# A change to a kernel

A Trainium2 kernel in raw Bass. Each change is traced through the code before it is run; then its result is given, and at the end why.

## The inputs

From the reference program:

~~~python
kernel_name = 'mk_prb_d1_jaxref_r8_c63ea5'
~~~

The reference program's inputs, by name, type and shape:

~~~text
L0_attn_x: float32 [4, 1024, 128]
L0_attn_W_attn: float32 [128, 384]
L0_attn_b_attn: float32 [384]
L0_attn_W_proj: float32 [128, 128]
L0_attn_b_proj: float32 [128]
L0_attn_score_gain: float32 []
L0_ffn_gate_w: float32 [128, 8]
L0_ffn_gate_b: float32 [8]
L0_ffn_w1: float32 [8, 128, 256]
L0_ffn_b1: float32 [8, 256]
L0_ffn_w2: float32 [8, 128, 256]
L0_ffn_b2: float32 [8, 256]
L0_ffn_wg: float32 [8, 256, 256]
L0_ffn_bg: float32 [8, 256]
L0_ffn_w3: float32 [8, 256, 128]
L0_ffn_b3: float32 [8, 128]
~~~

## The kernel

This version passes the check below. Parts that the changes do not touch are left out, as marked.

~~~python
from contextlib import ExitStack
import concourse.bass as bass
from concourse import mybir
F32 = mybir.dt.float32
BF16 = mybir.dt.bfloat16
I32 = mybir.dt.int32
ALU = mybir.AluOpType
ACT = mybir.ActivationFunctionType
AX = mybir.AxisListType.X
P = 128
LN_EPS = 1e-5
SMALL = 1e-6
HUGE = 1e30
HALF = 512
TERMS_Q = (0, 0, 1, 1, 0, 2)
TERMS_K = (0, 1, 0, 1, 2, 0)
VW = 10
SUM_R, SUM_U = 8, 9
def wait(engine, semaphore, value):
    if isinstance(value, int) and value <= 0:
        return
    engine.wait_ge(semaphore, value)
def layer_kernel(nc, x, w_attn, b_attn, w_proj, b_proj, score_gain, gate_w, gate_b,
                 w1, b1, w2, b2, wg, bg, w3, b3, out):
    B, T, C = x.shape
    E, _, F = w1.shape
    H = 16
    D = C // H
    N = B * T
    NT = N // P
    TB = T // P
    assert C == P and D == 8 and F == 2 * P
    TOPK = 2
    NX = -(-(N * TOPK + E * (P - 1)) // P)
    NX += NX % 2
    NQ = B * H // 4
    CH = T // HALF
    STEPS = [(c, j) for c in range(CH) for j in range(TB) if P * j < HALF * (c + 1)]
    NS = len(STEPS)
    NH = 2 * NS
    LOW = [max(0, P * j - HALF * c) for c, j in STEPS]
    DIAG = [P * j >= HALF * c for c, j in STEPS]
    ND = 2 * sum(DIAG)
    masks_to = lambda y: y // NH * ND + sum(DIAG[z // 2] for z in range(y % NH + 1))
    PIECES, MCOLS = [], TB - 1
# ... lines 46 to 58 left out
            short.remove(fits[0])
            PIECES.append([a, fits[0]])
    MCOLS += (TB - 1) // 2
    NP = len(PIECES)
    ENDS = [max(k for k in range(NS) if STEPS[k][0] == c) for c in range(CH)]
    LAST = [2 * max(k for k in range(NS) if STEPS[k][0] == c) + 1 for c in range(CH)]
    PIECE_AT = [m * 2 * NH // NP for m in range(NP)]
    PIECE_ACT = {4, 11, 18, 25}
    R_POOL = {6, 9, 12, 15, 17, 21, 23}
    RLAG, AVLAG = 2, 4
    NU, NR, NW, NSLOT = 8, 4, 4, 3
    LN_STEPS, ROUTE_M, ROUTE_EXP, ROUTE_STEPS = 9, 12, 13, 49
    NB, NW = 6, 4
    ctx = ExitStack()
    with ctx:
        def sb(name, shape, dt=F32):
            return ctx.enter_context(nc.sbuf_tensor(name, shape, dt))
        def sem(name):
            return ctx.enter_context(nc.semaphore(name))
        def dram(name, shape, dt=F32):
            return nc.dram_tensor(name, shape, dt, kind="Internal").ap()
# ... lines 80 to 116 left out
        bank = [ctx.enter_context(nc.psum_tensor(f"bank{i}", [P, 2, HALF], F32)) for i in range(4)]
# ... lines 118 to 126 left out
        part_a, part_v = sem("part_rounded"), sem("part_rest")
        part_out, v_out = sem("parts_stored"), sem("v_stored")
        route, r_mm, r_exp = sem("route"), sem("route_mm"), sem("route_exp")
        z_out, xs_out = sem("xs_zeroed"), sem("xs_scattered")
        qk_in = [sem("quad_in0"), sem("quad_in1")]
        s_ready, u_ready, w_done, w_mask = sem("scores_ready"), sem("u_ready"), sem("w_done"), sem("w_masked")
        r_ready = [sem(f"r_ready{i}") for i in range(NR)]
        r_used, u_used = sem("r_used"), sem("u_used")
        acc_ev = sem("acc_evacuated")
        y_out = [sem("sums_stored0"), sem("sums_stored1")]
        p_ready, p_used = sem("piece_ready"), sem("piece_used")
        fx = [sem("ffn_x_in0"), sem("ffn_x_in1")]
        fy = [sem("ffn_y_out0"), sem("ffn_y_out1")]
        f = {n: sem("ffn_" + n) for n in
             ("tx", "cx", "mx", "bx", "z", "tz", "cz", "mg", "bg", "sl", "ts", "cs", "my", "by")}
        m_row = sem("piece_sums_by_row")
        fin_in, fin_v, ms_t, rec_out = sem("final_in"), sem("final_vec"), sem("ms_transposed"), sem("rec_stored")
# ... lines 144 to 146 left out
        def tmp(name, shape, dt=F32):
            return phase.enter_context(nc.sbuf_tensor(name, shape, dt))
# ... lines 149 to 164 left out
        rce = tmp("rce", [P, 4, E])
        phase.close()
        QS = [tmp(f"QS{i}", [P, 2, T], BF16) for i in range(2)]
        KS = [tmp(f"KS{i}", [P, 4, T], BF16) for i in range(2)]
        VS = [tmp(f"VS{i}", [P, TB, 4, VW]) for i in range(2)]
        U = [tmp(f"U{i}", [P, 2, HALF]) for i in range(NU)]
        R = [tmp(f"R{i}", [P, 2, HALF]) for i in range(NR)]
        W = [tmp(f"W{i}", [P, 2, HALF]) for i in range(NW)]
        yq = [tmp(f"yq{i}", [P, CH, HALF]) for i in range(2)]
        junk_a, junk_v = tmp("junk_a", [P, HALF], BF16), tmp("junk_v", [P, HALF], BF16)
        phase.close()
        xt = [tmp(f"xt{i}", [P, C]) for i in range(2)]
        xT = [tmp(f"xT{i}", [P, C]) for i in range(2)]
        xb = [tmp(f"xb{i}", [P, 2 * F]) for i in range(2)]
        zb = [tmp(f"zb{i}", [P, F]) for i in range(2)]
        zT = [tmp(f"zT{i}", [P, 2, P]) for i in range(2)]
# ... lines 181 to 193 left out
        out_v = out.rearrange("b (t p) c -> p (b t) c", p=P)
        row = lambda v: v.rearrange("(a n) -> a n", a=1)
        acc_q = acc_d.rearrange("(q g) r t -> q g r t", g=4)
        qk_q = qk_d.rearrange("s (q hh r d) part t -> s q r part d hh t", hh=2, r=2, d=D)
        def rows_of(ap, n):
            return ap.to_broadcast([P, n])
        block = ctx.enter_context(nc.Block())
        @block.sync
        def _(sp):
            for b in range(B):
                sp.dma_start(x_t[:, b * TB:(b + 1) * TB, :], x_v[:, b * TB:(b + 1) * TB, :]).then_inc(x_in, 16)
            sp.dma_start(wa[:, :], w_attn).then_inc(w_in, 16)
            sp.dma_start(wgate[:, :], gate_w).then_inc(w_in, 16)
# ... lines 207 to 228 left out
            for e in range(E):
# ... lines 230 to 236 left out
                sp.dma_start(b3s[:, e, :], rows_of(b3[e:e + 1], C)).then_inc(w_ffn, 16)
            def load_quad(q, par):
                for r in range(2):
                    for k in range(len(TERMS_Q)):
                        rows = slice(64 * r + D * k, 64 * r + D * (k + 1))
                        sp.dma_start(QS[par][rows, :, :], qk_q[0, q, r, TERMS_Q[k]]).then_inc(qk_in[par], 16)
                        sp.dma_start(KS[par][rows, r::2, :], qk_q[1, q, r, TERMS_K[k]]).then_inc(qk_in[par], 16)
                sp.dma_start(VS[par][:, :, :, :].rearrange("p t g n -> p t (g n)"), v_d[q]).then_inc(qk_in[par], 16)
            def store_quad(q, i, par):
                sp.wait_ge(acc_ev, (q + 1) * CH)
                for g in range(4):
                    sp.dma_start(acc_q[q, g], yq[par][32 * g:32 * g + VW, :, :].rearrange("p c n -> p (c n)"),
                                 ).then_inc(y_out[par], 16)
# ... lines 250 to 255 left out
            with sp.Fori(0, NQ // 2 - 1) as i:
                for par in range(2):
                    store_quad(i * 2 + par, i, par)
                    sp.wait_ge(u_used, (i * 2 + (par + 1)) * NH)
                    load_quad(i * 2 + (par + 2), par)
            for par in range(2):
                store_quad(NQ - 2 + par, NQ // 2 - 1, par)
            for par in range(2):
                sp.wait_ge(y_out[par], 16 * 4 * NQ // 2)
            sp.wait_ge(xs_out, 16 * 2 * NT)
            sp.wait_ge(p_used, NP * NQ)
            xs_t = xs_d.rearrange("(k p) c -> k p c", p=P)
            def ffn_sp(i, par):
                wait(sp, f["tx"], i - 1)
                sp.dma_start(xt[par][:, :], xs_t[i]).then_inc(fx[par], 16)
            for i in range(2):
                ffn_sp(i, i)
# ... lines 273 to 297 left out
        def _(pool):
            pool.memset(ident[:, :], 0.0).then_inc(c_pool, 1)
            pool.memset(tri[:, :], 0.0).then_inc(c_pool, 1)
            pool.memset(ones[:, :], 1.0).then_inc(c_pool, 1)
            pool.wait_ge(c_pool, 3)
            pool.affine_select(out=ident[:, :], in_=ident[:, :], compare_op=ALU.not_equal, fill=1.0, base=0,
                               pattern=[[-1, P]], channel_multiplier=1).then_inc(c_pool, 1)
            pool.affine_select(out=tri[:, :], in_=ones[:, :], compare_op=ALU.is_gt, fill=0.0, base=0,
                               pattern=[[1, P]], channel_multiplier=-1).then_inc(c_pool, 1)
            pool.affine_select(out=causal[:, :], in_=ones[:, :], compare_op=ALU.is_ge, fill=0.0, base=0,
                               pattern=[[1, P]], channel_multiplier=-1).then_inc(c_pool, 1)
            pool.iota(iota8[:, :], [[1, E]], base=-E, channel_multiplier=0,
                      allow_small_or_imprecise_dtypes=True).then_inc(c_pool, 1)
            pool.iota(iota_t[:, :], [[P, NT]], base=0, channel_multiplier=0,
                      allow_small_or_imprecise_dtypes=True).then_inc(c_pool, 1)
            pool.iota(iota_x[:, :], [[1, NX]], base=0, channel_multiplier=0,
                      allow_small_or_imprecise_dtypes=True).then_inc(c_pool, 1)
            pool.wait_ge(c_pool, 9)
            pool.wait_ge(z_out, 16 * 8)
            pool.wait_ge(route, ROUTE_STEPS)
            for k in range(TOPK):
                for t in range(NT):
                    pool.indirect_dma_start(xs_d, bass.IndirectOffsetOnAxis(pos[:, k, t:t + 1], 0),
                                            xn[:, t, :], None).then_inc(xs_out, 16)
            def attention_pool(i, first, drain):
                for x in range(2 * NH):
                    if not drain and DIAG[x % NH // 2]:
                        pool.wait_ge(w_done, i * (2 * NH) + (x + 1))
                        pool.tensor_tensor(W[x % NW][:, :, 0:P], W[x % NW][:, :, 0:P],
                                           causal[:, :].unsqueeze(1).to_broadcast([P, 2, P]),
                                           ALU.mult).then_inc(w_mask, 1)
                    y = x - 1
                    if (y < 0 and first) or (y >= 0 and drain) or y % NH not in R_POOL:
                        continue
                    w = HALF - LOW[y % NH // 2]
                    if DIAG[y % NH // 2]:
                        pool.wait_ge(w_mask, i * (2 * ND) + masks_to(y))
                    else:
                        pool.wait_ge(w_done, i * (2 * NH) + (y + 1))
                    wait(pool, r_used, i * (2 * NH) + (y - NR + 1))
                    pool.tensor_tensor(R[y % NR][:, :, 0:w], W[y % NW][:, :, 0:w], W[y % NW][:, :, 0:w],
                                       ALU.mult).then_inc(r_ready[y % NR], 1)
            attention_pool(0, True, False)
            with pool.Fori(1, NQ // 2) as i:
                attention_pool(i, False, False)
            attention_pool(NQ // 2, False, True)
            for par in range(2):
                pool.wait_ge(fy[par], 16 * NX // 2)
            for t in range(NT):
                for k in range(TOPK):
                    pool.indirect_dma_start(gat[:, k, t, :], None, ys_d,
                                            bass.IndirectOffsetOnAxis(pos[:, k, t:t + 1], 0)).then_inc(gathered, 16)
        @block.scalar
        def _(act):
# ... lines 352 to 358 left out
            with act.Fori(0, B) as b:
                act.wait_ge(ln_v, (b + 1) * LN_STEPS)
                wait(act, tr_done, b)
                act.copy(xnb[:, :, :], xn[:, bass.ts(b, TB), :]).then_inc(xnb_ready, 1)
                act.wait_ge(tr_done, b + 1)
# ... lines 364 to 368 left out
                act.activation(qf[:, 1, :], bank[2][:, :, :].rearrange("p a n -> p (a n)"), ACT.Identity,
                               bias=bq[:, 1:2], accum_out=ksum[:, 0:1]).then_inc(qk_f, 1)
                for n in range(3):
                    for s in range(2):
                        if n == 0 and s == 0:
                            act.wait_ge(qk_f, b * 2 + 1)
                            wait(act, part_out, b * 32)
                        if n == 0 and s == 1:
                            act.wait_ge(k_c, b * 2 + 2)
                        if n:
                            act.wait_ge(part_v, b * 4 + (2 * n - 1 + s))
                        act.copy(parts[:, s, n, :], rest[:, s, :] if n else qf[:, s, :]).then_inc(part_a, 1)
            act.wait_ge(route, ROUTE_EXP)
            act.activation(rs[:, 5, :], rs[:, 4, :], ACT.Exp).then_inc(r_exp, 1)
            def attention_act(i, first, drain):
                for x in range(2 * NH):
                    par, h = divmod(x, NH)
                    if not drain:
                        w = HALF - LOW[h // 2]
                        act.wait_ge(s_ready, i * (2 * NH) + (x + 1))
                        wait(act, u_used, i * (2 * NH) + (x - NU + 1))
                        act.activation(U[x % NU][:, :, 0:w], bank[x % NSLOT][:, :, 0:w], ACT.Relu).then_inc(u_ready, 1)
                    z = x - AVLAG - 1
                    if z % NH in LAST and not ((z < 0 and first) or (z >= 0 and drain)):
                        q = i * 2 + z // NH
                        act.wait_ge(u_used, i * (2 * NH) + (z + 1))
                        if not (isinstance(q, int) and q < 2):
                            act.wait_ge(y_out[z // NH % 2], 64 * (i + z // NH // 2))
                        act.copy(yq[z // NH % 2][:, STEPS[z % NH // 2][0], :], bank[3][:, 0, :]).then_inc(acc_ev, 1)
                    y = x - RLAG
                    if not ((y < 0 and first) or (y >= 0 and drain)) and y % NH not in R_POOL:
                        w = HALF - LOW[y % NH // 2]
                        if DIAG[y % NH // 2]:
                            act.wait_ge(w_mask, i * (2 * ND) + masks_to(y))
                        else:
                            act.wait_ge(w_done, i * (2 * NH) + (y + 1))
                        wait(act, r_used, i * (2 * NH) + (y - NR + 1))
                        act.activation(R[y % NR][:, :, 0:w], W[y % NW][:, :, 0:w], ACT.Square,
                                       ).then_inc(r_ready[y % NR], 1)
                    for m in range(NP):
                        if not drain and (PIECE_AT[m] + 1) // 2 == h and m in PIECE_ACT:
                            q = i * 2 + par
                            act.wait_ge(p_ready, q * NP + (m + 1))
                            at = 0
                            for g, n, k, w, col in PIECES[m]:
                                last = act.activation(junk_a[:, at:at + w], bank[3][:, 1, at:at + w], ACT.Relu,
                                                      accum_out=msum_at(q, g, col))
                                at += w
                            last.then_inc(p_used, 1)
            def msum_at(q, g, col):
                return msum[:, q, g, col:col + 1] if isinstance(q, int) else msum[:, bass.ds(q, 1), g, col]
            attention_act(0, True, False)
            with act.Fori(1, NQ // 2) as i:
                attention_act(i, False, False)
            attention_act(NQ // 2, False, True)
            act.wait_ge(p_used, NP * NQ)
            for par in range(2):
                act.wait_ge(y_out[par], 16 * 4 * NQ // 2)
            ys_t = ys_d.rearrange("(k p) c -> k p c", p=P)
            def ffn_act(i, par, lo, hi):
                o = 1 - par
                if lo >= 6:
                    act.wait_ge(f["by"], i - 5)
                    act.dma_start(ys_t[i - 6], yb[par][:, :]).then_inc(fy[par], 16)
                if lo >= 0 and hi > 0:
                    act.wait_ge(f["tx"], i + 1)
                    wait(act, f["mx"], i - 1)
                    act.copy(xT[par][:, :], bank[0][:, 0, 0:P]).then_inc(f["cx"], 1)
                if lo >= 2 and hi > -2:
                    act.wait_ge(f["tz"], i - 1)
                    wait(act, f["mg"], i - 3)
                    act.copy(zT[par][:, :, :].rearrange("p a n -> p (a n)"), bank[1][:, 0, 0:F]).then_inc(f["cz"], 1)
                if lo >= 3 and hi > -3:
                    act.wait_ge(f["bg"], i - 2)
                    wait(act, f["ts"], i - 4)
                    act.activation(sg[o][:, :], gb[o][:, :], ACT.Silu).then_inc(f["sl"], 1)
                if lo >= 4 and hi > -4:
                    act.wait_ge(f["ts"], i - 3)
                    wait(act, f["my"], i - 5)
                    act.copy(sT[par][:, :, :].rearrange("p a n -> p (a n)"), bank[2][:, 0, 0:F]).then_inc(f["cs"], 1)
            for i in range(6):
# ... lines 450 to 456 left out
        def _(pe):
# ... lines 458 to 460 left out
            with pe.Fori(0, B) as b:
                pe.wait_ge(xnb_ready, b + 1)
                wait(pe, v_ev, b * 1)
                for t in range(TB):
                    last = pe.transpose(flat[0][:, t * P:(t + 1) * P], xnb[:, t, :], ident[:, :])
# ... lines 466 to 481 left out
            m_all = rt[4][:, :, :].rearrange("p t e -> p (t e)")
            pe.matmul(bank[3][:, 0, 0:NT * E], tri[:, :], m_all, start=True, stop=True).then_inc(r_mm, 1)
            pe.matmul(bank[3][:, 1, 0:NT * E], ones[:, :], m_all, start=True, stop=True).then_inc(r_mm, 1)
            def attention_pe(i, first, drain):
                for x in range(2 * NH):
                    par, h = divmod(x, NH)
                    def pieces(at_half):
                        for m in range(NP):
                            if not drain and PIECE_AT[m] == 2 * h + at_half:
                                wait(pe, p_used, (i * 2 + par) * NP + m)
                                at = 0
                                for g, n, k, w, _ in PIECES[m]:
                                    last = pe.matmul(bank[3][:, 1, at:at + w], QS[par][:, g // 2, P * n:P * (n + 1)],
                                                     KS[par][:, g, k:k + w], start=True, stop=True)
                                    at += w
                                last.then_inc(p_ready, 1)
                    if not drain:
                        c, j = STEPS[h // 2]
                        lo, p = LOW[h // 2], h % 2
                        if h == 0:
                            pe.wait_ge(qk_in[par], (i + 1) * (16 * 25))
                        wait(pe, w_done, i * (2 * NH) + (x - NSLOT + 1))
                        for r in range(2):
                            last = pe.matmul(bank[x % NSLOT][:, r, 0:HALF - lo], KS[par][:, 2 * p + r, P * j:P * (j + 1)],
                                             QS[par][:, p, HALF * c + lo:HALF * (c + 1)], start=True, stop=True)
                        last.then_inc(s_ready, 1)
                    pieces(0)
                    y, z = x - AVLAG, x - AVLAG - 1
                    has_r = not ((y < 0 and first) or (y >= 0 and drain))
                    has_u = not ((z < 0 and first) or (z >= 0 and drain))
                    if has_r:
                        pe.wait_ge(r_ready[y % NR], i * (2 * NH // NR) + (y // NR + 1))
                    if has_u:
                        average(z, U[z % NU], True).then_inc(u_used, 1)
                    if has_r:
                        if STEPS[y % NH // 2][1] == 0 and y % 2 == 0:
                            wait(pe, acc_ev, i * (2 * CH) + (y // NH * CH + STEPS[y % NH // 2][0]))
                        average(y, R[y % NR], False).then_inc(r_used, 1)
                    pieces(1)
            def average(y, src, of_u):
                c, j = STEPS[y % NH // 2]
                lo = LOW[y % NH // 2]
                for r in range(2):
                    g = y % 2 * 2 + r
                    last = pe.matmul(bank[3][32 * g:32 * g + VW, 0, lo:HALF],
                                     usel[:, :] if of_u else VS[y // NH % 2][:, j, g, :], src[:, r, 0:HALF - lo],
                                     start=(j == 0 and not of_u), stop=(y % NH // 2 in ENDS and of_u),
                                     skip_group_check=True)
                return last
            pe.wait_ge(part_a, 6 * B)
            pe.wait_ge(route, ROUTE_STEPS)
            attention_pe(0, True, False)
            with pe.Fori(1, NQ // 2) as i:
                attention_pe(i, False, False)
            attention_pe(NQ // 2, False, True)
            pe.wait_ge(p_used, NP * NQ)
            pe.wait_ge(w_ffn, 16 * 8 * E)
            def expert(k):
                return pe.value_load(te[0:1, k:k + 1] if isinstance(k, int) else te[0:1, bass.ds(k, 1)],
                                     min_val=0, max_val=E - 1)
            def ffn_pe(i, t, par, lo, hi):
                o = 1 - par
                if hi > 0:
                    pe.wait_ge(fx[par], (t + 1) * 16)
                    wait(pe, f["cx"], i)
                    pe.transpose(bank[0][:, 0, 0:P], xt[par][:, :], ident[:, :]).then_inc(f["tx"], 1)
                if lo >= 1 and hi > -1:
                    e = expert(i - 1)
                    pe.wait_ge(f["cx"], i)
                    wait(pe, f["bx"], i - 1)
                    pe.matmul(bank[0][:, 1, :], xT[o][:, :], w12[:, bass.ds(e, 1), :].rearrange("p a n -> p (a n)"),
                              start=True, stop=True).then_inc(f["mx"], 1)
                if lo >= 2 and hi > -2:
                    pe.wait_ge(f["z"], i - 1)
                    wait(pe, f["cz"], i - 2)
                    for k in range(2):
                        last = pe.transpose(bank[1][:, 0, k * P:(k + 1) * P], zb[par][:, k * P:(k + 1) * P], ident[:, :])
                    last.then_inc(f["tz"], 1)
                if lo >= 3 and hi > -3:
                    e = expert(i - 3)
                    pe.wait_ge(f["cz"], i - 2)
                    wait(pe, f["bg"], i - 3)
                    for k in range(2):
                        last = pe.matmul(bank[1][:, 1, 0:F], zT[o][:, k, :],
# ... lines 566 to 568 left out
                if lo >= 4 and hi > -4:
                    pe.wait_ge(f["sl"], i - 3)
                    wait(pe, f["cs"], i - 4)
                    for k in range(2):
                        last = pe.transpose(bank[2][:, 0, k * P:(k + 1) * P], sg[par][:, k * P:(k + 1) * P], ident[:, :])
                    last.then_inc(f["ts"], 1)
                if lo >= 5:
                    e = expert(i - 5)
                    pe.wait_ge(f["cs"], i - 4)
                    wait(pe, f["by"], i - 5)
                    for k in range(2):
                        last = pe.matmul(bank[2][:, 1, 0:C], sT[o][:, k, :],
# ... lines 581 to 588 left out
            for i in range(NX, NX + 5):
                ffn_pe(i, i // 2, i % 2, 9, NX - i)
            pe.wait_ge(acc_ev, CH * NQ)
            pe.wait_ge(m_row, 1)
            for n in range(TB):
# ... lines 594 to 607 left out
        def _(vec):
# ... lines 609 to 647 left out
            vec.wait_ge(w_in, 16 * (7 + 2 * TB))
            vec.tensor_tensor(bq_s[:, :], bq[:, 0:1], gsign[:, 0:1], ALU.mult).then_inc(s_gain, 1)
            vec.reciprocal(gsign[:, 2:3], gsign[:, 1:2]).then_inc(s_gain, 1)
            flat3 = bank[3][:, :, :].rearrange("p a n -> p (a n)")
            with vec.Fori(0, B) as b:
                vec.wait_ge(v_mm, b + 1)
                wait(vec, v_out, b * 64)
                for hq in range(4):
                    four = slice(hq * 4 * D, (hq + 1) * 4 * D)
# ... lines 657 to 662 left out
                vec.wait_ge(qk_f, b * 2 + 2)
                vec.tensor_scalar(ksum[:, 1:2], ksum[:, 0:1], 1.0 / T, None, ALU.mult).then_inc(k_c, 1)
                vec.wait_ge(k_c, b * 2 + 1)
                vec.tensor_scalar(qf[:, 1, :], qf[:, 1, :], ksum[:, 1:2], None, ALU.subtract).then_inc(k_c, 1)
                for n in range(2):
                    for s in range(2):
# ... lines 669 to 673 left out
            steps = [0]
            def chain(instruction):
                steps[0] += 1
                instruction.then_inc(route, 1)
                vec.wait_ge(route, steps[0])
# ... lines 679 to 730 left out
            chain(vec.tensor_reduce(rxs[:, :], rx[:, :, :], AX, ALU.add))
            chain(vec.tensor_scalar(te[:, :], rxs[:, :], float(E - 1), None, ALU.min))
            assert steps[0] == ROUTE_STEPS, steps
            def attention_vec(i):
                for x in range(2 * NH):
                    par, h = divmod(x, NH)
                    for m in range(NP):
                        if (PIECE_AT[m] + 1) // 2 == h and m not in PIECE_ACT:
                            q = i * 2 + par
                            vec.wait_ge(p_ready, q * NP + (m + 1))
                            at = 0
                            for g, n, k, w, col in PIECES[m]:
                                to = msum[:, q, g, col:col + 1] if isinstance(q, int) else msum[:, bass.ds(q, 1), g, col]
                                last = vec.tensor_scalar(junk_v[:, at:at + w], bank[3][:, 1, at:at + w], 0.0, None,
                                                         ALU.max, ALU.add, accum_out=to)
                                at += w
                            last.then_inc(p_used, 1)
                    w = HALF - LOW[h // 2]
                    vec.wait_ge(u_ready, i * (2 * NH) + (x + 1))
                    y = x - NW
                    wait(vec, r_ready[y % NR], i * (2 * NH // NR) + (y // NR + 1))
                    vec.scalar_tensor_tensor(W[x % NW][:, :, 0:w], bank[x % NSLOT][:, :, 0:w], 0.0,
                                             U[x % NU][:, :, 0:w], ALU.max, ALU.mult).then_inc(w_done, 1)
            vec.wait_ge(part_out, 16 * 2 * B)
            vec.wait_ge(v_out, 16 * 4 * B)
            for par in range(2):
                vec.memset(QS[par][:, :, :], 0.0).then_inc(c_vec, 1)
                vec.memset(KS[par][:, :, :], 0.0).then_inc(c_vec, 1)
            attention_vec(0)
            with vec.Fori(1, NQ // 2) as i:
                attention_vec(i)
            vec.wait_ge(p_used, NP * NQ)
            for par in range(2):
                vec.wait_ge(y_out[par], 16 * 4 * NQ // 2)
            vec.wait_ge(w_ffn, 16 * 8 * E)
            def expert(k):
                return vec.value_load(te[0:1, k:k + 1] if isinstance(k, int) else te[0:1, bass.ds(k, 1)],
                                      min_val=0, max_val=E - 1)
            def ffn_vec(i, t, par, lo, hi):
                o = 1 - par
                if lo >= 1 and hi > -1:
# ... lines 772 to 775 left out
                    vec.wait_ge(f["bx"], i)
                    wait(vec, f["tz"], i - 2)
                    vec.tensor_tensor(zb[o][:, :], xb[o][:, 0:F], xb[o][:, F:2 * F], ALU.mult).then_inc(f["z"], 1)
                if lo >= 3 and hi > -3:
                    e = expert(i - 3)
                    vec.wait_ge(f["mg"], i - 2)
                    wait(vec, f["sl"], i - 4)
                    vec.tensor_tensor(gb[o][:, :], bank[1][:, 1, 0:F], bgs[:, bass.ds(e, 1), :].rearrange("p a n -> p (a n)"),
                                      ALU.add).then_inc(f["bg"], 1)
                if lo >= 5:
                    e = expert(i - 5)
                    vec.wait_ge(f["my"], i - 4)
                    wait(vec, fy[o], (t + (par - 7) // 2 + 1) * 16)
                    vec.tensor_tensor(yb[o][:, :], bank[2][:, 1, 0:C], b3s[:, bass.ds(e, 1), :].rearrange("p a n -> p (a n)"),
                                      ALU.add).then_inc(f["by"], 1)
# ... lines 791 to 806 left out
            vec.wait_ge(fin_v, 1)
            vec.tensor_scalar(fw[:, 2, :], fw[:, 1, :], 2.0 / T, SMALL, ALU.mult, ALU.add).then_inc(fin_v, 1)
            vec.wait_ge(fin_v, 2)
            vec.tensor_scalar(fw[:, 1, :], fw[:, 2, :], gsign[0:n64, 2:3], None, ALU.mult).then_inc(fin_v, 1)
            vec.wait_ge(fin_v, 3)
            vec.tensor_tensor(fw[:, 2, :], fw[:, 1, :], fw[:, 1, :], ALU.mult).then_inc(fin_v, 1)
            vec.wait_ge(fin_v, 4)
            vec.tensor_tensor(fw[:, 1, :], fw[:, 2, :], fw[:, 2, :], ALU.mult).then_inc(fin_v, 1)
            vec.wait_ge(fin_v, 5)
            vec.scalar_tensor_tensor(fw[:, 2, :], fw[:, 1, :], SMALL, sums[:, 0, :], ALU.mult, ALU.add).then_inc(fin_v, 1)
            vec.wait_ge(fin_v, 6)
            vec.reciprocal(fw[:, 0, :], fw[:, 2, :]).then_inc(fin_v, 1)
# ... lines 819 to 828 left out
            for b in range(B):
                vec.wait_ge(y_in[b % 2], 16 * 2 * H * (b // 2 + 1))
                vec.tensor_tensor(yT[b % 2][:, :], yT[b % 2][:, :], rb[b % 2][:, :], ALU.mult).then_inc(yn_ready, 1)
                for hb in range(2):
                    vec.wait_ge(proj, 2 * b + hb + 1)
                    half = xr[:, b * TB + 4 * hb:b * TB + 4 * hb + 4, :].rearrange("p t c -> p (t c)")
                    vec.tensor_tensor(half, bank[1 + hb][:, 0, :], half, ALU.add).then_inc(res_half, 1)
_INS = ["L0_attn_x", "L0_attn_W_attn", "L0_attn_b_attn", "L0_attn_W_proj", "L0_attn_b_proj", "L0_attn_score_gain",
        "L0_ffn_gate_w", "L0_ffn_gate_b", "L0_ffn_w1", "L0_ffn_b1", "L0_ffn_w2", "L0_ffn_b2", "L0_ffn_wg",
        "L0_ffn_bg", "L0_ffn_w3", "L0_ffn_b3"]
def kernel(**inputs):
# ... lines 840 to 844 left out
    for name in _INS:
# ... lines 846 to 849 left out
        args.append(nc.dram_tensor("in_" + name, a.shape, mybir.dt.from_np(a.dtype), kind="ExternalInput").ap())
    shape = np.asarray(inputs["L0_attn_x"]).shape
    args.append(nc.dram_tensor("out", shape, F32, kind="ExternalOutput").ap())
# ... lines 853 to 856 left out
~~~

## The check

Each version is built for the chip and then run in the instruction-level simulator with its race detector on. The run must end, and the outputs must be finite and agree with the reference within bounds. A version can fail by a data race, a semaphore race, a deadlock, NaN or inf, wrong values, a read of memory that it has not written, or a refusal by the build. The simulator fills memory that was never written with NaN and refuses most reads of bytes that still belong to an earlier tile. The race detector takes semaphore waits and drains, with what follows from them, as order. Queue order serves between TensorE's matmuls and transposes, except in the row-tile case below; on another engine it does not order a compute instruction's write after an earlier compute instruction's read, whatever the distance. It also counts as data races, when nothing orders them, two engines on one PSUM bank and 32-partition quadrant, reads included; two matmuls from different row tiles of one tiling mode into one bank and quadrant; and two Pool instructions in which different Q7 cores both read or both write the same 16 partitions, the cores being counted from each operand's start partition. A wait on an engine's compute instruction covers its earlier compute instructions. Most reads of SBUF or PSUM bytes last written under another tensor's name are refused, padding included.

## Change 1, to the kernel above

~~~diff
--- before.py
+++ after.py
@@ -62,13 +62,24 @@
     NP = len(PIECES)
     ENDS = [max(k for k in range(NS) if STEPS[k][0] == c) for c in range(CH)]
     LAST = [2 * max(k for k in range(NS) if STEPS[k][0] == c) + 1 for c in range(CH)]
-    PIECE_AT = [m * 2 * NH // NP for m in range(NP)]
-    PIECE_ACT = {4, 11, 18, 25}
-    R_POOL = {6, 9, 12, 15, 17, 21, 23}
-    RLAG, AVLAG = 2, 4
-    NU, NR, NW, NSLOT = 8, 4, 4, 3
+    PLAN = ["V", "VA", "V", "V", "V", "VA", "V", "VA", "V", "A", "V", "", "A", "", "V", "",
+            "V", "VA", "V", "VA", "V", "VA", "V", "VA"]
+    PIECE_OF = [(h, e) for h in range(NH) for e in PLAN[h]]
+    assert len(PIECE_OF) == NP
+    R_POOL = {1, 3, 5, 7, 8, 10, 12, 14, 17, 19, 21, 23}
+    RLAG, AVLAG = 2, 5
+    NU, NW = 8, 8
+    NSLOT, NPB = 5, 2
+    QUAD_SLOTS = -(-4 * NS // NSLOT) * NSLOT
+    slot_of = lambda n: n % (4 * NS) % NSLOT
+    def slot_free(n):
+        q, k = divmod(n, 4 * NS)
+        v = q * QUAD_SLOTS + k - NSLOT
+        return v // QUAD_SLOTS * 4 * NS + min(v % QUAD_SLOTS + 1, 4 * NS)
+    def pieces_done(m, engine):
+        q, k = divmod(m, NP)
+        return q * sum(e == engine for _, e in PIECE_OF) + sum(e == engine for _, e in PIECE_OF[:k + 1])
     LN_STEPS, ROUTE_M, ROUTE_EXP, ROUTE_STEPS = 9, 12, 13, 49
-    NB, NW = 6, 4
     ctx = ExitStack()
     with ctx:
         def sb(name, shape, dt=F32):
@@ -130,11 +141,11 @@
         z_out, xs_out = sem("xs_zeroed"), sem("xs_scattered")
         qk_in = [sem("quad_in0"), sem("quad_in1")]
         s_ready, u_ready, w_done, w_mask = sem("scores_ready"), sem("u_ready"), sem("w_done"), sem("w_masked")
-        r_ready = [sem(f"r_ready{i}") for i in range(NR)]
+        r_ready = [sem(f"r_ready{i}") for i in range(NW)]
         r_used, u_used = sem("r_used"), sem("u_used")
         acc_ev = sem("acc_evacuated")
         y_out = [sem("sums_stored0"), sem("sums_stored1")]
-        p_ready, p_used = sem("piece_ready"), sem("piece_used")
+        p_ready, p_used = sem("piece_ready"), {"V": sem("piece_used_vec"), "A": sem("piece_used_act")}
         fx = [sem("ffn_x_in0"), sem("ffn_x_in1")]
         fy = [sem("ffn_y_out0"), sem("ffn_y_out1")]
         f = {n: sem("ffn_" + n) for n in
@@ -168,7 +179,6 @@
         KS = [tmp(f"KS{i}", [P, 4, T], BF16) for i in range(2)]
         VS = [tmp(f"VS{i}", [P, TB, 4, VW]) for i in range(2)]
         U = [tmp(f"U{i}", [P, 2, HALF]) for i in range(NU)]
-        R = [tmp(f"R{i}", [P, 2, HALF]) for i in range(NR)]
         W = [tmp(f"W{i}", [P, 2, HALF]) for i in range(NW)]
         yq = [tmp(f"yq{i}", [P, CH, HALF]) for i in range(2)]
         junk_a, junk_v = tmp("junk_a", [P, HALF], BF16), tmp("junk_v", [P, HALF], BF16)
@@ -197,6 +207,11 @@
         qk_q = qk_d.rearrange("s (q hh r d) part t -> s q r part d hh t", hh=2, r=2, d=D)
         def rows_of(ap, n):
             return ap.to_broadcast([P, n])
+        score = lambda n: bank[slot_of(n) // 2][:, slot_of(n) % 2, :]
+        piece = lambda m: bank[2 + m % NPB][:, 1, :]
+        def wait_pieces(engine):
+            for e in "VA":
+                engine.wait_ge(p_used[e], pieces_done(NP * NQ - 1, e))
         block = ctx.enter_context(nc.Block())
         @block.sync
         def _(sp):
@@ -263,7 +278,7 @@
             for par in range(2):
                 sp.wait_ge(y_out[par], 16 * 4 * NQ // 2)
             sp.wait_ge(xs_out, 16 * 2 * NT)
-            sp.wait_ge(p_used, NP * NQ)
+            wait_pieces(sp)
             xs_t = xs_d.rearrange("(k p) c -> k p c", p=P)
             def ffn_sp(i, par):
                 wait(sp, f["tx"], i - 1)
@@ -322,7 +337,7 @@
             def attention_pool(i, first, drain):
                 for x in range(2 * NH):
                     if not drain and DIAG[x % NH // 2]:
-                        pool.wait_ge(w_done, i * (2 * NH) + (x + 1))
+                        pool.wait_ge(w_done, i * (4 * NH) + 2 * (x + 1))
                         pool.tensor_tensor(W[x % NW][:, :, 0:P], W[x % NW][:, :, 0:P],
                                            causal[:, :].unsqueeze(1).to_broadcast([P, 2, P]),
                                            ALU.mult).then_inc(w_mask, 1)
@@ -333,10 +348,9 @@
                     if DIAG[y % NH // 2]:
                         pool.wait_ge(w_mask, i * (2 * ND) + masks_to(y))
                     else:
-                        pool.wait_ge(w_done, i * (2 * NH) + (y + 1))
-                    wait(pool, r_used, i * (2 * NH) + (y - NR + 1))
-                    pool.tensor_tensor(R[y % NR][:, :, 0:w], W[y % NW][:, :, 0:w], W[y % NW][:, :, 0:w],
-                                       ALU.mult).then_inc(r_ready[y % NR], 1)
+                        pool.wait_ge(w_done, i * (4 * NH) + 2 * (y + 1))
+                    pool.tensor_tensor(W[y % NW][:, :, 0:w], W[y % NW][:, :, 0:w], W[y % NW][:, :, 0:w],
+                                       ALU.mult).then_inc(r_ready[y % NW], 1)
             attention_pool(0, True, False)
             with pool.Fori(1, NQ // 2) as i:
                 attention_pool(i, False, False)
@@ -385,43 +399,43 @@
                     par, h = divmod(x, NH)
                     if not drain:
                         w = HALF - LOW[h // 2]
-                        act.wait_ge(s_ready, i * (2 * NH) + (x + 1))
                         wait(act, u_used, i * (2 * NH) + (x - NU + 1))
-                        act.activation(U[x % NU][:, :, 0:w], bank[x % NSLOT][:, :, 0:w], ACT.Relu).then_inc(u_ready, 1)
-                    z = x - AVLAG - 1
+                        for r in range(2):
+                            act.wait_ge(s_ready, i * (4 * NH) + (2 * x + r + 1))
+                            act.activation(U[x % NU][:, r, 0:w], score(2 * x + r)[:, 0:w], ACT.Relu).then_inc(u_ready, 1)
+                    for m, (at_h, e) in enumerate(PIECE_OF):
+                        if not drain and at_h == h and e == "A":
+                            q = i * 2 + par
+                            act.wait_ge(p_ready, q * NP + (m + 1))
+                            at = 0
+                            for g, n, k, w, col in PIECES[m]:
+                                last = act.activation(junk_a[:, at:at + w], piece(m)[:, at:at + w], ACT.Relu,
+                                                      accum_out=msum_at(q, g, col))
+                                at += w
+                            last.then_inc(p_used["A"], 1)
+                    y = x - RLAG
+                    if not ((y < 0 and first) or (y >= 0 and drain)) and y % NH not in R_POOL:
+                        w = HALF - LOW[y % NH // 2]
+                        if DIAG[y % NH // 2]:
+                            act.wait_ge(w_mask, i * (2 * ND) + masks_to(y))
+                        else:
+                            act.wait_ge(w_done, i * (4 * NH) + 2 * (y + 1))
+                        act.activation(W[y % NW][:, :, 0:w], W[y % NW][:, :, 0:w], ACT.Square,
+                                       ).then_inc(r_ready[y % NW], 1)
+                    z = x - AVLAG
                     if z % NH in LAST and not ((z < 0 and first) or (z >= 0 and drain)):
                         q = i * 2 + z // NH
                         act.wait_ge(u_used, i * (2 * NH) + (z + 1))
                         if not (isinstance(q, int) and q < 2):
                             act.wait_ge(y_out[z // NH % 2], 64 * (i + z // NH // 2))
                         act.copy(yq[z // NH % 2][:, STEPS[z % NH // 2][0], :], bank[3][:, 0, :]).then_inc(acc_ev, 1)
-                    y = x - RLAG
-                    if not ((y < 0 and first) or (y >= 0 and drain)) and y % NH not in R_POOL:
-                        w = HALF - LOW[y % NH // 2]
-                        if DIAG[y % NH // 2]:
-                            act.wait_ge(w_mask, i * (2 * ND) + masks_to(y))
-                        else:
-                            act.wait_ge(w_done, i * (2 * NH) + (y + 1))
-                        wait(act, r_used, i * (2 * NH) + (y - NR + 1))
-                        act.activation(R[y % NR][:, :, 0:w], W[y % NW][:, :, 0:w], ACT.Square,
-                                       ).then_inc(r_ready[y % NR], 1)
-                    for m in range(NP):
-                        if not drain and (PIECE_AT[m] + 1) // 2 == h and m in PIECE_ACT:
-                            q = i * 2 + par
-                            act.wait_ge(p_ready, q * NP + (m + 1))
-                            at = 0
-                            for g, n, k, w, col in PIECES[m]:
-                                last = act.activation(junk_a[:, at:at + w], bank[3][:, 1, at:at + w], ACT.Relu,
-                                                      accum_out=msum_at(q, g, col))
-                                at += w
-                            last.then_inc(p_used, 1)
             def msum_at(q, g, col):
                 return msum[:, q, g, col:col + 1] if isinstance(q, int) else msum[:, bass.ds(q, 1), g, col]
             attention_act(0, True, False)
             with act.Fori(1, NQ // 2) as i:
                 attention_act(i, False, False)
             attention_act(NQ // 2, False, True)
-            act.wait_ge(p_used, NP * NQ)
+            wait_pieces(act)
             for par in range(2):
                 act.wait_ge(y_out[par], 16 * 4 * NQ // 2)
             ys_t = ys_d.rearrange("(k p) c -> k p c", p=P)
@@ -485,39 +499,39 @@
             def attention_pe(i, first, drain):
                 for x in range(2 * NH):
                     par, h = divmod(x, NH)
-                    def pieces(at_half):
-                        for m in range(NP):
-                            if not drain and PIECE_AT[m] == 2 * h + at_half:
-                                wait(pe, p_used, (i * 2 + par) * NP + m)
-                                at = 0
-                                for g, n, k, w, _ in PIECES[m]:
-                                    last = pe.matmul(bank[3][:, 1, at:at + w], QS[par][:, g // 2, P * n:P * (n + 1)],
-                                                     KS[par][:, g, k:k + w], start=True, stop=True)
-                                    at += w
-                                last.then_inc(p_ready, 1)
                     if not drain:
                         c, j = STEPS[h // 2]
                         lo, p = LOW[h // 2], h % 2
                         if h == 0:
                             pe.wait_ge(qk_in[par], (i + 1) * (16 * 25))
-                        wait(pe, w_done, i * (2 * NH) + (x - NSLOT + 1))
                         for r in range(2):
-                            last = pe.matmul(bank[x % NSLOT][:, r, 0:HALF - lo], KS[par][:, 2 * p + r, P * j:P * (j + 1)],
-                                             QS[par][:, p, HALF * c + lo:HALF * (c + 1)], start=True, stop=True)
-                        last.then_inc(s_ready, 1)
-                    pieces(0)
+                            wait(pe, w_done, i * (4 * NH) + slot_free(2 * x + r))
+                            pe.matmul(score(2 * x + r)[:, 0:HALF - lo], KS[par][:, 2 * p + r, P * j:P * (j + 1)],
+                                      QS[par][:, p, HALF * c + lo:HALF * (c + 1)], start=True, stop=True).then_inc(s_ready, 1)
+                    for m, (at_h, e) in enumerate(PIECE_OF):
+                        if not drain and at_h == h:
+                            before = PIECE_OF[m - NPB][1]
+                            wait(pe, p_used[before], i * pieces_done(2 * NP - 1, before)
+                                 + pieces_done(par * NP + m - NPB, before))
+                            at = 0
+                            for g, n, k, w, _ in PIECES[m]:
+                                last = pe.matmul(piece(m)[:, at:at + w], QS[par][:, g // 2, P * n:P * (n + 1)],
+                                                 KS[par][:, g, k:k + w], start=True, stop=True)
+                                at += w
+                            last.then_inc(p_ready, 1)
                     y, z = x - AVLAG, x - AVLAG - 1
                     has_r = not ((y < 0 and first) or (y >= 0 and drain))
                     has_u = not ((z < 0 and first) or (z >= 0 and drain))
                     if has_r:
-                        pe.wait_ge(r_ready[y % NR], i * (2 * NH // NR) + (y // NR + 1))
-                    if has_u:
+                        pe.wait_ge(r_ready[y % NW], i * (2 * NH // NW) + (y // NW + 1))
+                    if has_u and z % NH not in LAST:
                         average(z, U[z % NU], True).then_inc(u_used, 1)
                     if has_r:
                         if STEPS[y % NH // 2][1] == 0 and y % 2 == 0:
                             wait(pe, acc_ev, i * (2 * CH) + (y // NH * CH + STEPS[y % NH // 2][0]))
-                        average(y, R[y % NR], False).then_inc(r_used, 1)
-                    pieces(1)
+                        average(y, W[y % NW], False).then_inc(r_used, 1)
+                        if y % NH in LAST:
+                            average(y, U[y % NU], True).then_inc(u_used, 1)
             def average(y, src, of_u):
                 c, j = STEPS[y % NH // 2]
                 lo = LOW[y % NH // 2]
@@ -534,7 +548,8 @@
             with pe.Fori(1, NQ // 2) as i:
                 attention_pe(i, False, False)
             attention_pe(NQ // 2, False, True)
-            pe.wait_ge(p_used, NP * NQ)
+            wait_pieces(pe)
+            pe.wait_ge(acc_ev, CH * NQ)
             pe.wait_ge(w_ffn, 16 * 8 * E)
             def expert(k):
                 return pe.value_load(te[0:1, k:k + 1] if isinstance(k, int) else te[0:1, bass.ds(k, 1)],
@@ -734,23 +749,23 @@
             def attention_vec(i):
                 for x in range(2 * NH):
                     par, h = divmod(x, NH)
-                    for m in range(NP):
-                        if (PIECE_AT[m] + 1) // 2 == h and m not in PIECE_ACT:
+                    for m, (at_h, e) in enumerate(PIECE_OF):
+                        if at_h == h and e == "V":
                             q = i * 2 + par
                             vec.wait_ge(p_ready, q * NP + (m + 1))
                             at = 0
                             for g, n, k, w, col in PIECES[m]:
                                 to = msum[:, q, g, col:col + 1] if isinstance(q, int) else msum[:, bass.ds(q, 1), g, col]
-                                last = vec.tensor_scalar(junk_v[:, at:at + w], bank[3][:, 1, at:at + w], 0.0, None,
+                                last = vec.tensor_scalar(junk_v[:, at:at + w], piece(m)[:, at:at + w], 0.0, None,
                                                          ALU.max, ALU.add, accum_out=to)
                                 at += w
-                            last.then_inc(p_used, 1)
+                            last.then_inc(p_used["V"], 1)
                     w = HALF - LOW[h // 2]
-                    vec.wait_ge(u_ready, i * (2 * NH) + (x + 1))
-                    y = x - NW
-                    wait(vec, r_ready[y % NR], i * (2 * NH // NR) + (y // NR + 1))
-                    vec.scalar_tensor_tensor(W[x % NW][:, :, 0:w], bank[x % NSLOT][:, :, 0:w], 0.0,
-                                             U[x % NU][:, :, 0:w], ALU.max, ALU.mult).then_inc(w_done, 1)
+                    wait(vec, r_used, i * (2 * NH) + (x - NW + 1))
+                    for r in range(2):
+                        vec.wait_ge(u_ready, i * (4 * NH) + (2 * x + r + 1))
+                        vec.scalar_tensor_tensor(W[x % NW][:, r, 0:w], score(2 * x + r)[:, 0:w], 0.0,
+                                                 U[x % NU][:, r, 0:w], ALU.max, ALU.mult).then_inc(w_done, 1)
             vec.wait_ge(part_out, 16 * 2 * B)
             vec.wait_ge(v_out, 16 * 4 * B)
             for par in range(2):
@@ -759,7 +774,7 @@
             attention_vec(0)
             with vec.Fori(1, NQ // 2) as i:
                 attention_vec(i)
-            vec.wait_ge(p_used, NP * NQ)
+            wait_pieces(vec)
             for par in range(2):
                 vec.wait_ge(y_out[par], 16 * 4 * NQ // 2)
             vec.wait_ge(w_ffn, 16 * 8 * E)
~~~

### Trace

1. Hunks in order.
 - Constants: `PLAN`/`PIECE_OF` replace `PIECE_AT`/`PIECE_ACT`. New `R_POOL`, `AVLAG` 5, `NW` 8, `NSLOT` 5, `NPB` 2, `slot_of`, `slot_free`, `pieces_done`. `NB` and `NR` are gone.
 - Semaphores: eight `r_ready`; `p_used` becomes a dict of two.
 - SBUF: the `R` buffers go and `W` grows to eight.
 - Lambdas `score` and `piece`, and helper `wait_pieces`.
 - sp: the final wait.
 - pool: `w_done` counts double; the square is in place in `W`.
 - act: U per half, pieces earlier, square in place, accumulator copy last.
 - pe: scores per half, pieces per `PLAN`, U average for `LAST` moved beside its R average, extra `acc_ev` wait.
 - vec: per-half `W`, with `r_used` in place of `r_ready`.

2. Sizes. `PLAN` has 24 entries, so NH = 24, NS = 12, CH = 2, T = 1024, TB = 8. The first chunk has j = 0..3 and the second j = 0..7, which is 12 steps. `LAST` is [7, 23], `ENDS` is [3, 11], ND is 16. `PLAN` holds 19 V and 9 A, 28 in all. Four heads with 28 blocks of 128 columns fill 28 pieces of 512, so the assert is consistent (the packing lines are left out). SBUF loses four R buffers of 4 KiB per partition and gains four W buffers of the same size, so space does not change. Five more semaphores are a small addition. Uses of `NB` or `NR` in left-out lines cannot be seen.

3. PSUM map. Each `bank[i]` is two 2 KiB banks. Slots 0..4 are bank[0] both halves, bank[1] both halves and bank[2] half 0. Pieces use bank[2] and bank[3] half 1; sums use bank[3] half 0. All eight banks are distinct, so no score shares a bank with a piece.

4. Is a score slot overwritten early? `slot_of(n)` is n % 48 % 5 and QUAD_SLOTS is 50.
 - n = 0: v = -5 gives -48 + 46 = -2, skipped at i = 0; in the loop it is 96i - 2, half 45 of the previous quad, which has slot 0.
 - n = 5: v = 0 gives 1, half 0.
 - n = 49: v = 46 gives 47, half 46, slot 1.
 - n = 50: gives 48, half 47, slot 2.
 - n = 51 and 52: v = 48 and 49, clipped to 48; the last users, halves 43 and 44, are earlier.
 - n = 95: v = 92 gives 48 + 43 = 91, half 90, slot 2, equal to 47 % 5.

 The vec read of each half follows `u_ready` at 2x+r+1, which act raises after its own read. PE, act and vec therefore take each bank in turn.

5. Do the piece waits name the right engine? For m = 0, `PIECE_OF[-2]` is V and `pieces_done(-2, "V")` is -19 + 19 = 0. For m = 1 it is A, -9 + 9 = 0. In the loop the bases are 38i and 18i, all pieces of the previous pair of quads. For m = 2 it is V with count 1, piece 0. For m = 28 + 0 it is V with 19, through piece 26. NP is even, so the parity of `piece(m)` holds across quads. Each count is raised by one engine in order, and `wait_pieces` asks 19·NQ and 9·NQ, the true totals.

6. W in place. Vec writes W[x%8] after `r_used` reaches x-7, meaning the PE average of x-8. PE had waited `r_ready[y % 8]`, raised by the square, which waited `w_done` 2(y+1) or `w_mask`; the mask waited both halves too. The old vec wait on `r_ready` is thus covered transitively. Could `r_ready[s]` be raised out of order by Pool and act? The square of y+8 needs the new W, which needs `r_used` for y, after PE consumed the earlier value. Per slot there are 6 increments per i, and the wait is 6i + y//8 + 1; y = -1 uses slot 7 with 6i + 0. Correct. Pool's operands all start at partition 0, so each Q7 core stays in its own partitions. Mask then square on Pool is separated by `w_mask`.

7. U buffers. Act waits `u_used` x-7. PE at iteration 12 issues U6, R7, U7, so counts stay in index order; iteration 13 skips z = 7 and issues R8. At x = 4 of the next i, y = -1 gives U23, and at x = 5 z = -1 is skipped; drain stops there as well. Each U average follows `r_ready` of the same index, hence `w_done` and `u_ready`, and act's overwrite is also after vec's read.

8. Sums bank. R of j = 0 starts with lo = 0 and clears the whole bank in its quadrant before U of the same index adds. U of `ENDS` stops last. Act copies z = 7 at x = 12 after `u_used` 8; by TensorE's in-order completion R7 is done too. R8 at iteration 13 waits `acc_ev` 1 and R9 queues behind it. The next quad's R24 at iteration 29 waits `acc_ev` 2, raised at act iteration 28. The z formula equals x-5 in both versions, so the `y_out` counts are unchanged. No PE write to that bank falls inside the copy.

9. Reload by sp. `u_used` at the quad's end is now U23, issued after R23 and all pieces of that quad. It therefore covers QS, KS and VS reads. Every DMA in `load_quad` raises 16, and 25 of them give the 400 PE asks.

10. Deadlock? PE iteration x needs vec iteration x-2 half 0, and at the quad edge x-1 half 0 (n = 49 needs half 46, which is x = 23) or x-2 half 1 (n = 50 and 51 need half 47). Vec x-1 needs act U x-1, scores of x-1 and `r_used` x-8, issued at PE iteration x-4. Act U x needs `u_used` x-7, issued at PE x-2. PE's `r_ready` x-5 comes from act iteration x-3 or Pool iteration x-4, the latter needing `w_done` x-4. Pieces of PE iteration x follow its scores and precede its average waits; they need piece m-2 from iterations at most x-1. The A piece of act iteration x comes before the copy that needs PE iteration x. Every dependency points backward in iteration or earlier in program order, so the cycle is not formed.

11. Phase end. The last V piece precedes vec's last W reads, but PE's own averages waited on squares of those W values, and PE also waits `acc_ev` CH·NQ. Act's copy and all score reads are over before ffn writes bank 0..2. sp, act and vec wait for `y_out`, which follows every average, mask and square, so reuse of W and U memory is ordered. At entry, `part_a` and `route` cover prior readers of bank[2] and bank[3], the new first users; part of those phases is left out.

12. Python names. `w` is rebound in act's piece loop, but the U instruction precedes it and the square recomputes it; vec computes `w` after its pieces. The operands are legal: score and piece operands are PSUM for PE, act and vec only, and Pool touches SBUF alone.

13. Weighing. No fault was found. The riskiest new access is the in-place W reuse shared by four engines; `wait(vec, r_used, i * (2 * NH) + (x - NW + 1))` closes it. The slot reuse over the quad edge is closed by `slot_free`. What remains is unseen use of removed names. The forecast is a pass.

Verdict before the run: it passes the check (chance of passing: 88 in 100).

### Result

The version failed with a data race.

~~~text
RaceCondition: Single-core race (core 0)
WRITE(junk_v) without proper synchronization with prior op WRITE(junk_v) which is DVE instruction #231, but this WRITE is only synchronized with DVE instructions through #230.
Prior Instruction I-5427 : DVE TensorScalarPtr wait:S[piece_ready]>=1 out=[dt.bfloat16@junk_v_set:[[512, 128], [1, 512]], dt.float32@msum_set:[[640, 128], [1, 1]]] in=[dt.float32@bank2_set+512:[[1024, 128], [1, 512]], 0] op0=AluOpType.max reverse0=False op1=AluOpType.add reverse1=False apply_transpose=False is_tensor_scalar_addr=False is_scalar_tensor_tensor=False is_tensor_tensor_scan=False negate_second_output=False  update:S[piece_used_vec]++1
Current Instruction I-5433 : DVE TensorScalarPtr wait:S[piece_ready]>=2 out=[dt.bfloat16@junk_v_set:[[512, 128], [1, 512]], dt.float32@msum_set+1:[[640, 128], [1, 1]]] in=[dt.float32@bank3_set+512:[[1024, 128], [1, 512]], 0] op0=AluOpType.max reverse0=False op1=AluOpType.add reverse1=False apply_transpose=False is_tensor_scalar_addr=False is_scalar_tensor_tensor=False is_tensor_tensor_scan=False negate_second_output=False  update:S[piece_used_vec]++1
~~~

## Why change 1 failed

Another version passed the same check. Against the failing version:

~~~diff
--- before.py
+++ after.py
@@ -181,7 +181,7 @@
         U = [tmp(f"U{i}", [P, 2, HALF]) for i in range(NU)]
         W = [tmp(f"W{i}", [P, 2, HALF]) for i in range(NW)]
         yq = [tmp(f"yq{i}", [P, CH, HALF]) for i in range(2)]
-        junk_a, junk_v = tmp("junk_a", [P, HALF], BF16), tmp("junk_v", [P, HALF], BF16)
+        junk = [tmp(f"junk{i}", [P, HALF], BF16) for i in range(NPB)]
         phase.close()
         xt = [tmp(f"xt{i}", [P, C]) for i in range(2)]
         xT = [tmp(f"xT{i}", [P, C]) for i in range(2)]
@@ -409,7 +409,7 @@
                             act.wait_ge(p_ready, q * NP + (m + 1))
                             at = 0
                             for g, n, k, w, col in PIECES[m]:
-                                last = act.activation(junk_a[:, at:at + w], piece(m)[:, at:at + w], ACT.Relu,
+                                last = act.activation(junk[m % NPB][:, at:at + w], piece(m)[:, at:at + w], ACT.Relu,
                                                       accum_out=msum_at(q, g, col))
                                 at += w
                             last.then_inc(p_used["A"], 1)
@@ -756,7 +756,7 @@
                             at = 0
                             for g, n, k, w, col in PIECES[m]:
                                 to = msum[:, q, g, col:col + 1] if isinstance(q, int) else msum[:, bass.ds(q, 1), g, col]
-                                last = vec.tensor_scalar(junk_v[:, at:at + w], piece(m)[:, at:at + w], 0.0, None,
+                                last = vec.tensor_scalar(junk[m % NPB][:, at:at + w], piece(m)[:, at:at + w], 0.0, None,
                                                          ALU.max, ALU.add, accum_out=to)
                                 at += w
                             last.then_inc(p_used["V"], 1)
~~~

The message names two VectorE writes of `junk_v`: I-5427 (`piece_ready`>=1, bank2, piece 0) and I-5433 (`piece_ready`>=2, bank3, piece 1). `PLAN` gives V at h = 0 and h = 1, so both pieces are vec's, and both write `junk_v[:, at:at + w]` from column 0.

Before the change PE waited `wait(pe, p_used, (i * 2 + par) * NP + m)` ahead of piece m. The next `p_ready` therefore implied that piece m-1 was consumed, and its scratch write with it. With `NPB` = 2, PE waits only for piece m-2. For m = 1 at i = 0 the count is 0, so nothing is waited, and `p_ready` >= 2 says nothing about #231. The `u_ready` waits between do not follow from #231 either. By the check's rule, queue order outside TensorE does not supply the order.

The repair's `junk[m % NPB]` gives adjacent pieces different scratch. Piece m reuses that of m-2, which PE's `p_used[before]` wait covers whether vec or act took it. The act hunk moves to the same pair. This is a real order, not silence.

On a chip (not run), no printed line reads `junk_v`, so the order of its two writes cannot change a result; the `msum` columns differ. Only the checker objects.

The trace in hindsight. No step visited the scratch outputs. Step 5 closed the piece waits with "Each count is raised by one engine in order", testing only the PSUM piece banks, and step 12 checked which memory the operands sit in without asking what protects `junk_v`. It was assumed that waits sufficient for the double-buffered input also served the single-buffered output.

The removed `wait(pe, p_used, ... + m)` should have been listed with everything it ordered. For m = 1 the new wait is 0, as step 5 itself computed, while `PLAN` puts pieces 0 and 1 both on V with one `junk_v`. That, with the stated rule on queue order, gives the race.

Step 13's "No fault was found" falls with it. Step 11 also misspeaks of "vec's last W reads": vec writes W there and reads scores and U. The recounted numbers of steps 4 and 5 hold. `junk_a` was safe: A pieces are never adjacent in `PIECE_OF`.

To carry over. When a producer's wait is relaxed from the previous item to the one before it, list every buffer the old wait ordered, write-only scratch outputs of the consumer included, and check each against the new count.
